# A change to a kernel

A Trainium2 kernel in raw Bass. Each change is traced through the code before it is run; then its result is given, and at the end why.

## The inputs

The reference program's inputs, by name, type and shape:

~~~text
x: float32 [12500, 64]
src: int32 [400000]
dst: int32 [400000]
edge_attr_64: float32 [400000, 64]
edge_type_16: int32 [400000]
L0_gnn_W: float32 [3, 16, 64, 64]
L0_gnn_W_root: float32 [3, 64, 64]
L0_gnn_bias: float32 [3, 64]
L1_gnn_Wf1: float32 [64, 64]
L1_gnn_bf1: float32 [64]
L1_gnn_Wf2: float32 [64, 64]
L1_gnn_bf2: float32 [64]
L1_gnn_Wl: float32 [64, 64]
L1_gnn_bl: float32 [64]
L1_gnn_gamma: float32 [64]
L1_gnn_beta: float32 [64]
~~~

## The kernel

This version passes the check below. Parts that the changes do not touch are left out, as marked.

~~~python
import concourse.bass as bass
from concourse import mybir
from contextlib import ExitStack
P = 128
N, D, R, E = 12500, 64, 16, 400000
LAYERS = 3
EPS = 1e-5
TILES = -(-N // P)
NP = TILES * P
FULL = N // P
REST = N - FULL * P
C = 5
# ... lines 13 to 28 left out
BANK = 512
# ... lines 30 to 35 left out
def gnn_program(nc, x, src, dst, edge_attr, edge_type, w_rel, w_root, bias,
# ... lines 37 to 46 left out
    with ctx:
# ... lines 48 to 72 left out
        ident = sb("ident", [P, P])
        ones = sb("ones", [P, P])
        before = sb("before", [P, P])
# ... lines 76 to 119 left out
        ps = ctx.enter_context(nc.psum_tensor("ps", [P, 8 * BANK], F32))
        def bank(b, width=BANK):
            return ps[:, b * BANK:b * BANK + width]
# ... lines 123 to 162 left out
        onehot_turned = psem("onehot_turned")
        onehot_t_ready = psem("onehot_t_ready")
# ... lines 165 to 197 left out
        with nc.Block() as block:
# ... lines 199 to 219 left out
            def _(dve):
# ... lines 221 to 227 left out
                nc.vector.tensor_scalar(ident[:, :], iota[:, :], part[:, 0:1], None, ALU.is_equal)
# ... lines 229 to 244 left out
        with nc.Block() as block:
            @block.tensor
            def _(pe):
                nc.tensor.matmul(bank(7), ones[0:1, :], base_f[:, 0:BANK], start=True, stop=True)
                nc.tensor.matmul(bank(6, NG - BANK), ones[0:1, :], base_f[:, BANK:NG], start=True, stop=True)
                for k, w in enumerate((wl_t, wf1_t, wf2_t)):
                    ins = nc.tensor.transpose(ps[0:D, 5 * BANK + k * D:5 * BANK + (k + 1) * D], wraw[:, k, :],
                                              ident[0:D, 0:D])
                ins.then_inc(turned, 1)
                n = 0
                for rows_f in (dst_rows, idx_rows):
                    v = rows_f.rearrange("q (b p c) -> q b p c", b=NB, c=C)
                    for b in range(NB):
                        for c in range(C):
                            if n >= 4:
                                pe.wait_ge(untangled, 1 + n - 3)
                            nc.tensor.transpose(bank(n % 4, GB), v[:, b, :, c], ident[0:GB, 0:GB]).then_inc(turned, 1)
                            n += 1
            @block.vector
            def _(dve):
# ... lines 265 to 269 left out
                for to in (norm, idx):
                    v = to[:, :].rearrange("p (b g c) -> p b g c", b=NB, c=C)
                    for b in range(NB):
                        for c in range(C):
                            dve.wait_ge(turned, n + 2)
                            nc.vector.tensor_copy(v[:, b, :, c], bank(n % 4, GB)).then_inc(untangled, 1)
# ... lines 276 to 279 left out
                nc.vector.tensor_tensor(lv[:, 0:BANK, :], dv[:, 0:BANK, :],
                                        bank(7).unsqueeze(2).to_broadcast([P, BANK, C]), ALU.subtract)
                link(dve, nc.vector.tensor_tensor(lv[:, BANK:NG, :], dv[:, BANK:NG, :],
                                                  bank(6, NG - BANK).unsqueeze(2).to_broadcast([P, NG - BANK, C]),
# ... lines 284 to 328 left out
        def count_pass():
            with nc.Block() as block:
                @block.vector
                def _(dve):
# ... lines 333 to 335 left out
                    def body(i, last):
                        for s in range(SLOTS):
                            if s + 1 < SLOTS:
                                operands(i, s + 1)
                            elif not last:
                                operands(i + 1, 0)
                            n = i * SLOTS + s
                            at = cnt[:, bass.ds(window(dve, i, s), W)]
                            dve.wait_ge(sum_ready, n + 1)
                            dve.wait_ge(sum_taken, n + 2)
                            nc.vector.tensor_tensor(at, at, ps[0:R, s * BANK:s * BANK + W], ALU.add).then_inc(sum_taken, 1)
                    dve.sem_inc(sum_taken, 2)
                    operands(0, 0)
                    with dve.Fori(0, ITERS - 1) as i:
                        body(i, False)
                    body(ITERS - 1, True)
# ... lines 352 to 402 left out
        def layer_pass(layer, first_round):
# ... lines 404 to 406 left out
            with nc.Block() as block:
# ... lines 408 to 427 left out
                def _(dve):
                    dve.sem_inc(sum_taken, SLOTS)
                    dve.sem_inc(filled_done, 1)
                    with dve.Fori(0, ITERS) as i:
                        for s in range(SLOTS):
# ... lines 433 to 457 left out
                            if rank:
                                dve.wait_ge(filled_done, n + 1)
                                nc.vector.tensor_tensor(place[:, :, :], bank(6, C * BK).rearrange(
# ... lines 461 to 470 left out
                            if count or rank:
                                dve.wait_ge(filled_done, n + 1)
                                nc.vector.tensor_tensor(filled[:, :], filled[:, :], bank(7, BK),
# ... lines 474 to 477 left out
                def _(pe):
                    with pe.Fori(0, ITERS) as i:
                        for s in range(SLOTS):
                            n = i * SLOTS + s
                            if count or rank:
                                pe.wait_ge(bucket_ready, n + 1)
                                pe.wait_ge(filled_done, n + 1)
                                if rank:
                                    nc.tensor.matmul(bank(6, C * BK), before_b[:, :], bucket_b[:, :, :].rearrange(
                                        "p c b -> p (c b)"), start=True, stop=False)
                                    for c in range(C - 1):
                                        nc.tensor.matmul(bank(6, C * BK)[:, (c + 1) * BK:C * BK].rearrange(
                                            "p (c b) -> p c b", b=BK), ones_b[:, :], bucket_b[:, c:c + 1, :].to_broadcast(
                                            [P, C - 1 - c, BK]), start=False, stop=(c == C - 2))
                                for c in range(C):
                                    ins = nc.tensor.matmul(bank(7, BK), ones_b[:, :], bucket_b[:, c, :],
                                                           start=(c == 0), stop=(c == C - 1))
                                ins.then_inc(bucket_sums, 1)
                            if first_layer:
                                pe.wait_ge(types_ready, n + 1)
                                for c in range(C):
                                    ins = nc.tensor.transpose(ps[0:R, 2 * BANK + c * P:2 * BANK + (c + 1) * P],
                                                              types[:, s, c, :], ident[:, :])
                                ins.then_inc(types_turned, 1)
                                at = cnt[:, bass.ds(window(pe, i, s), W)]
                                pe.wait_ge(types_t_ready, n + 1)
                                for c in range(C):
                                    ins = nc.tensor.matmul(ps[:, BANK + c * W:BANK + (c + 1) * W], types_t[:, c, :], at,
                                                           start=True, stop=True)
                                ins.then_inc(norms_ready, 1)
                            pe.wait_ge(weights_ready, n + 1)
                            pe.wait_ge(gathered[s], i * (16 * C) + 16 * C)
                            pe.wait_ge(sum_taken, n + SLOTS)
                            for c in range(C):
                                ins = nc.tensor.matmul(ps[0:D, 0:W], rows[:, s, c, :], onehot_w[:, s, c, :],
                                                       start=(c == 0), stop=(c == C - 1))
                            ins.then_inc(sum_ready, 1)
            clear_pass_sems()
        def message_pass(windowed):
            with nc.Block() as block:
                @block.sync
                def _(sp):
                    av = edge_attr.rearrange("(g p c) d -> g p (c d)", p=P, c=C)
                    def body(i, first):
                        for s in range(SLOTS):
                            n = i * SLOTS + s
                            if windowed:
                                row = window(sp, i, s)
                            if not first:
                                sp.wait_ge(scattered[s], i * (16 * C))
                            sp.dma_start(attr[:, s, :, :].rearrange("p c d -> p (c d)"),
                                         av[bass.ds(n, 1), :, :].rearrange("o p f -> p (o f)")
                                         ).then_inc(attr_ready[s], 16)
                            if windowed:
                                sp.dma_start(window_in[:, s, :], wxh[bass.ds(row, W), :]).then_inc(window_ready[s], 16)
                            else:
                                sp.dma_start(idx_ring[:, s, :], dst_idx[:, chunk_cols(i, s)]).then_inc(idx_ready[s], 16)
                            sp.dma_start(slot_ring[:, s, :], etf[:, chunk_cols(i, s)].bitcast(I32)
                                         ).then_inc(slots_ready[s], 16)
                    body(0, True)
                    with sp.Fori(1, ITERS) as i:
                        body(i, False)
                    for s in range(SLOTS):
                        sp.wait_ge(scattered[s], ITERS * 16 * C)
                @block.gpsimd
                def _(pool):
                    def gather(i, s):
                        pool.wait_ge(idx_ready[s], i * 16 + 16)
                        nc.gpsimd.sem_inc(pool_go, 1)
                        for c in range(C):
                            nc.gpsimd.indirect_dma_start(
                                out=rows[:, s, c, :], out_offset=None, in_=wxh,
                                in_offset=bass.IndirectOffsetOnAxis(ap=idx_ring[:, s, c:c + 1], axis=0),
                            ).then_inc(gathered[s], 16)
                    with pool.Fori(0, ITERS) as i:
                        if not windowed:
                            for s in range(SLOTS):
                                gather(i, s)
                        for s in range(SLOTS):
                            pool.wait_ge(slots_ready[s], i * 16 + 16)
                            pool.wait_ge(msg_ready, i * SLOTS + s + 2)
                            nc.gpsimd.sem_inc(pool_go, 1)
                            for c in range(C):
                                nc.gpsimd.indirect_dma_start(
                                    out=bucketed, in_=msgs[:, s, c, :], in_offset=None,
                                    out_offset=bass.IndirectOffsetOnAxis(ap=slot_ring[:, s, c:c + 1], axis=0),
                                ).then_inc(scattered[s], 16)
                @block.tensor
                def _(pe):
                    def turn(i, s):
                        pe.wait_ge(attr_ready[s], i * 16 + 16)
                        nc.tensor.sem_inc(pe_go, 1)
                        for c in range(C):
                            ins = nc.tensor.transpose(ps[0:D, 2 * BANK + c * P:2 * BANK + (c + 1) * P],
                                                      attr[:, s, c, :], ident[:, :])
                        ins.then_inc(attr_turned, 1)
                    def turn_onehot(i, s):
                        if windowed:
                            pe.wait_ge(onehot_made, i * SLOTS + s + 1)
                            nc.tensor.sem_inc(pe_go, 1)
                            for c in range(C):
                                ins = nc.tensor.transpose(ps[0:W, 6 * BANK + c * P:6 * BANK + (c + 1) * P],
                                                          onehot[:, s, c, :], ident[:, :])
                            ins.then_inc(onehot_turned, 1)
                    def hidden(i, s):
                        pe.wait_ge(attr_t_ready, i * SLOTS + s + 1)
                        nc.tensor.sem_inc(pe_go, 1)
                        nc.tensor.matmul(ps[0:D, 4 * BANK:5 * BANK], wf1_t[:, :], attr_t[:, 0:BANK],
                                         start=True, stop=True)
                        nc.tensor.matmul(ps[0:D, 5 * BANK:4 * BANK + GE], wf1_t[:, :], attr_t[:, BANK:GE],
                                         start=True, stop=True).then_inc(hid_ready, 1)
                    def spread_window(i, s):
                        if windowed:
                            pe.wait_ge(onehot_t_ready, i * SLOTS + s + 1)
                            pe.wait_ge(window_ready[s], i * 16 + 16)
                            pe.wait_ge(wrows_ready, i * SLOTS + s + 1)
                            for c in range(C):
                                ins = nc.tensor.matmul(ps[:, c * D:(c + 1) * D], onehot_t[:, c * P:(c + 1) * P],
                                                       window_in[:, s, :], start=True, stop=True)
                            ins.then_inc(wrows_made, 1)
                    def filt(i, s):
                        pe.wait_ge(hid_t_ready, i * SLOTS + s + 1)
                        pe.wait_ge(msg_ready, i * SLOTS + s + 1)
                        for c in range(C):
                            ins = nc.tensor.matmul(ps[:, BANK + c * D:BANK + (c + 1) * D], hid_t[:, c * P:(c + 1) * P],
                                                   wf2_t[:, :], start=True, stop=True)
                        ins.then_inc(filt_ready, 1)
                    def body(i, last):
                        for s in range(SLOTS):
                            hidden(i, s)
                            spread_window(i, s)
                            if s + 1 < SLOTS:
                                turn(i, s + 1)
                                turn_onehot(i, s + 1)
                            elif not last:
# ... lines 613 to 621 stand in the diff
                def _(act):
                    act.sem_inc(wrows_ready, 1)
                    with act.Fori(0, ITERS) as i:
                        for s in range(SLOTS):
                            n = i * SLOTS + s
                            act.wait_ge(attr_turned, n + 1)
                            nc.scalar.copy(attr_t[:, :], ps[0:D, 2 * BANK:2 * BANK + GE]).then_inc(attr_t_ready, 1)
                            if windowed:
                                act.wait_ge(onehot_turned, n + 1)
                                nc.scalar.copy(onehot_t[:, :], ps[0:W, 6 * BANK:6 * BANK + GE]
                                               ).then_inc(onehot_t_ready, 1)
                            act.wait_ge(hid_ready, n + 1)
                            nc.scalar.activation(hid_t[0:D, :], ps[0:D, 4 * BANK:4 * BANK + GE], ACT.Silu,
                                                 bias=bf1_sb[:, 0:1]).then_inc(hid_t_ready, 1)
                            if windowed:
                                act.wait_ge(wrows_made, n + 1)
                                nc.scalar.copy(rows[:, s].rearrange("p c d -> p (c d)"), ps[:, 0:C * D]
                                               ).then_inc(wrows_ready, 1)
                @block.vector
                def _(dve):
                    def window_onehot(i, s):
                        if windowed:
                            make_onehot(i, s, False).then_inc(onehot_made, 1)
                    def body(i, first, last):
                        for s in range(SLOTS):
                            n = i * SLOTS + s
                            if s + 1 < SLOTS:
                                window_onehot(i, s + 1)
                            elif not last:
                                window_onehot(i + 1, 0)
                            nc.vector.tensor_scalar(lo_i[:, s, :], idx[:, chunk_cols(i, s)], 4, P - 1,
                                                    ALU.logical_shift_right, ALU.bitwise_and).then_inc(lo_made, 1)
                            if not first:
                                dve.wait_ge(scattered[s], i * (16 * C))
                            dve.wait_ge(lo_made, n + 1)
                            nc.vector.tensor_copy(msgs[:, s, :, D], lo_i[:, s, :])
                            dve.wait_ge(filt_ready, n + 1)
                            if windowed:
                                dve.wait_ge(wrows_ready, n + 2)
                            else:
                                dve.wait_ge(gathered[s], i * (16 * C) + 16 * C)
                            nc.vector.tensor_tensor(msgs[:, s, :, 0:D], ps[:, BANK:BANK + C * D].rearrange(
                                "p (c d) -> p c d", c=C), rows[:, s], ALU.mult).then_inc(msg_ready, 1)
                    dve.sem_inc(msg_ready, 1)
                    window_onehot(0, 0)
                    body(0, True, False)
                    with dve.Fori(1, ITERS - 1) as i:
                        body(i, False, False)
                    body(ITERS - 1, False, True)
            clear_pass_sems()
        def bucket_plan():
            flat = x1[:, :, :].rearrange("p t d -> p (t d)")
            thr = flat[:, 0:C]
            reach = flat[:, C:C + C * BK].rearrange("p (c b) -> p c b", c=C)
            at = C + C * BK
            whole = flat[:, at:at + BK]
            floor_c = flat[0:BK, at + BK:at + BK + 1]
            groups_c = flat[0:BK, at + BK + 1:at + BK + 2]
            last_c = flat[0:BK, at + BK + 2:at + BK + 3]
            groups_w = flat[0:BK, at + 2 * BK:at + 2 * BK + P]
            at += 2 * BK + P
            part_thr = flat[:, at:at + 1]
            at += 1
            giota_i = flat[0:BK, at:at + NSG].bitcast(I32)
            giota = flat[0:BK, at + NSG:at + 2 * NSG]
            begun = flat[0:BK, at + 2 * NSG:at + 3 * NSG]
            planned = sem("planned")
            with nc.Block() as block:
                @block.gpsimd
                def _(pool):
                    nc.gpsimd.iota(giota_i, pattern=[[1, NSG]], base=0, channel_multiplier=0).then_inc(iota_done, 1)
                @block.vector
                def _(dve):
                    link(dve, nc.vector.tensor_scalar(thr, iota[:, 0:C], float(GE), float(GE), ALU.mult, ALU.add))
                    link(dve, nc.vector.tensor_scalar(part_thr, part[:, :], float(GE * C), None,
                                                      ALU.mult))
                    link(dve, nc.vector.tensor_scalar(thr, thr, part_thr, None, ALU.add))
                    link(dve, nc.vector.tensor_tensor(reach, filled[:, :].unsqueeze(1).to_broadcast([P, C, BK]),
                                                      thr.unsqueeze(2).to_broadcast([P, C, BK]), ALU.is_ge))
                    link(dve, nc.vector.tensor_reduce(whole, reach.rearrange("p c b -> p b c"), axis=AX.X, op=ALU.add))
                    dve.sem_inc(planned, 1)
# ... lines 703 to 733 left out
        def bucket_pass():
            with nc.Block() as block:
# ... lines 736 to 755 left out
                def _(dve):
# ... lines 757 to 761 left out
                    def body(i, last):
                        for s in range(SITER):
                            if s + 1 < SITER:
                                place_onehot(i, s + 1)
                            elif not last:
                                place_onehot(i + 1, 0)
                            n = i * SITER + s
                            node = dve.value_load(base_s[0:1, bass.ds(n, 1)], min_val=0, max_val=NP - P)
                            at = agg[:, bass.ds(node, P)]
                            dve.wait_ge(sum_ready, n + 1)
                            dve.wait_ge(sum_taken, n + SITER)
                            nc.vector.tensor_tensor(at, at, ps[0:D, s * BANK:s * BANK + P], ALU.add).then_inc(sum_taken, 1)
                    dve.sem_inc(sum_taken, SITER)
                    place_onehot(0, 0)
                    with dve.Fori(0, NSG // SITER - 1) as i:
                        body(i, False)
                    body(NSG // SITER - 1, True)
# ... lines 779 to 825 left out
        def build(layer, centred):
            rel = layer < LAYERS
            last = 2
# ... lines 829 to 836 left out
            with nc.Block() as block:
                @block.scalar
                def _(act):
                    act.sem_inc(evac_s, 2)
                    with act.Fori(0, TILES // 2) as i:
                        for k in range(2):
# ... lines 843 to 851 left out
                            if rel:
                                act.wait_ge(tile_prod, t + 1)
                                act.wait_ge(tile_stored[k], i * 16 + 16)
                                nc.scalar.copy(rel_out[:, k, BANK:2 * BANK],
                                               bank(2 * k + 1)).then_inc(evac_s, 1)
                @block.vector
                def _(dve):
# ... lines 859 to 861 left out
                    with dve.Fori(0, TILES // 2) as i:
                        for k in range(2):
# ... lines 864 to 871 left out
                            nc.vector.tensor_copy(rel_out[:, k, 0:min(width, BANK)],
                                                  bank(2 * k, min(width, BANK)))
# ... lines 874 to 880 left out
                def _(pe):
                    ahead = 2 if centred else 0
                    with pe.Fori(0, TILES // 2) as i:
                        for k in range(2):
                            t = i * 2 + k
                            if centred:
                                pe.wait_ge(tile_in, t + 1)
                                nc.tensor.sem_inc(pe_go, 1)
                                nc.tensor.transpose(ps[0:D, (6 + k) * BANK:(6 + k) * BANK + P], rows_in[:, k, :],
                                                    ident[:, :]).then_inc(tile_turned, 1)
                            pe.wait_ge(tile_feat, t + 1 + ahead)
                            pe.wait_ge(evac_v, t + 1)
                            if rel:
                                pe.wait_ge(evac_s, t + 1)
                                for b in range(2):
                                    nc.tensor.matmul(bank(2 * k + b), feat[0:D, k, :],
# ... lines 897 to 900 left out
                            else:
                                nc.tensor.matmul(bank(2 * k, D), feat[:, k, :], wl_t[:, :],
# ... lines 903 to 918 left out
        def rows_of_agg(to, plus):
            with nc.Block() as block:
# ... lines 921 to 928 left out
                def _(pe):
                    with pe.Fori(0, TILES // 2) as i:
                        for k in range(2):
# ... lines 932 to 934 left out
                            nc.tensor.transpose(bank(k, D), feat[0:D, k, :], ident[0:D, 0:D]).then_inc(tile_turned, 1)
                @block.vector
                def _(dve):
                    dve.sem_inc(evac_v, 2)
                    with dve.Fori(0, TILES // 2) as i:
                        for k in range(2):
# ... lines 941 to 943 left out
                            if plus is None:
                                ins = nc.vector.tensor_copy(dst_ap, bank(k, D))
                            else:
                                ins = nc.vector.tensor_tensor(dst_ap, plus[:, bass.ds(t, 1), :].rearrange(
                                    "p o d -> p (o d)"), bank(k, D), ALU.add)
# ... lines 949 to 1028 left out
~~~

## The check

Each version is built for the chip and then run in the instruction-level simulator with its race detector on. The run must end, and the outputs must be finite and agree with the reference within bounds. A version can fail by a data race, a semaphore race, a deadlock, NaN or inf, wrong values, a read of memory that it has not written, or a refusal by the build. The simulator fills memory that was never written with NaN and refuses most reads of bytes that still belong to an earlier tile.

## Change 1, to the kernel above

~~~diff
--- before.py
+++ after.py
@@ -613,9 +613,13 @@
                                 turn(i + 1, 0)
                                 turn_onehot(i + 1, 0)
                             filt(i, s)
+                    def dense(n):
+                        for _ in range(n):
+                            nc.tensor.matmul(bank(7)[:, P:2 * P], ident[:, :], ident[:, :], start=True, stop=True)
                     turn(0, 0)
                     turn_onehot(0, 0)
                     with pe.Fori(0, ITERS - 1) as i:
+                        dense(12)
                         body(i, False)
                     body(ITERS - 1, True)
                 @block.scalar
~~~

### Trace

1. The diff has one hunk in the TensorE block of `message_pass`. It adds `dense(n)`, which issues `n` fp32 matmuls `ident.T @ ident` into `bank(7)[:, P:2 * P]` with `start=True, stop=True`, and calls `dense(12)` at the head of every `pe.Fori(0, ITERS - 1)` trip, before `body(i, False)`. Touched: PSUM bank 7, SBUF `ident`. No semaphore is incremented or waited on.

2. Address of the new write. `bank(7)` is `ps[:, 3584:4096]`, so the slice is `ps[:, 3712:3840]`, all 128 partitions, columns 128 to 255 of bank 7. The output is 128 fp32 columns inside one bank, both operands are SBUF, K = M = N = 128. `ident` was written by `tensor_scalar(ident[:, :], ...)` in an earlier block, before any pass. The operands are legal and initialised.

3. Who else uses bank 7 in this block? `GE`: with `E = 400000`, `C = 5`, and `av` grouped as `(g p c)`, a group has 128 × 5 = 640 edges; `ps[0:D, 5 * BANK:4 * BANK + GE]` is then 128 columns wide, consistent with `GE` = 640. The definition is left out. `turn_onehot` writes `ps[0:W, 6 * BANK + c * P:...]` for c = 0..4: columns 3072 to 3711. Chunk c = 4 is 3584 to 3711, columns 0 to 127 of bank 7. ScalarE reads `ps[0:W, 6 * BANK:6 * BANK + GE]`, columns 3072 to 3711, so it reads bank 7, partitions 0..W−1.

4. Do the bytes overlap? The copy ends at 3711, `dense` begins at 3712. They are disjoint, so no data is overwritten. `start=True` clears written-bits over bank 7, but every writer there overwrites without accumulating (transposes, `start=True` matmuls), so the values in columns 0 to 127 survive. Values stay right if timing is safe.

5. Do they share a bank × quadrant at the same time? The Trainium skill, "PSUM — Partial Sum Buffer", states that a TensorE write and a ScalarE read of one bank × quadrant collide even at disjoint columns, and that PSUM must be guarded by bank, not by address. `dense` covers all four quadrants; the copy covers at least quadrant 0. The question is whether a semaphore orders them.

6. Trip i = 0, windowed. PE issues `turn(0, 0)`, then `turn_onehot(0, 0)`, whose last transpose does `then_inc(onehot_turned, 1)`: value 1. The next PE instructions are the 12 `dense` matmuls, with no wait before them. ScalarE, n = 0: `act.wait_ge(attr_turned, 1)`, copy of `attr_t`, `act.wait_ge(onehot_turned, 1)`, then the copy out of banks 6 and 7 with `then_inc(onehot_t_ready, 1)`. PE first waits on that copy in `spread_window(0, 0)` with `pe.wait_ge(onehot_t_ready, 1)`, which comes after `dense(12)` and `hidden(0, 0)`. ScalarE waits for nothing that follows `dense` before its copy: `onehot_turned` fires on the transpose that precedes it. The 12 writes to bank 7 and the ScalarE read of bank 7 are unordered in both directions.

7. Middle trip i = k, m = k·SLOTS. The previous body ended with `turn(k, 0)`, `turn_onehot(k, 0)` (`onehot_turned` = m + 1), then `filt(k − 1, SLOTS − 1)`, which waits `hid_t_ready` ≥ m and `msg_ready` ≥ m. `hid_t_ready` = m comes from ScalarE's Silu for n = m − 1, which precedes the onehot copy for n = m in ScalarE's program. `msg_ready` ≥ m means the VectorE multiply for n = m − 2, older still. Neither wait covers the copy for n = m, so `dense` again runs free against it. The same holds on the last loop trip, i = ITERS − 2; `body(ITERS - 1, True)` has no `dense`.

8. In the original, the next bank-7 write after a copy is `turn_onehot` for n + 1, issued after `spread_window` waited `onehot_t_ready` ≥ n + 1. That wait is the guard `dense` stands outside.

9. Non-windowed pass: `turn_onehot` and the onehot copy are skipped; ScalarE reads banks 2–3 and 4–5, VectorE bank 1. Bank 7 belongs to PE alone there, and that call is clean. The call sites of `message_pass` are left out; the `windowed` path is fully built in the printed code.

10. Semaphores: no count or wait value changes, and `dense` waits on nothing, so no cycle and no ambiguous wait can arise. The PSUM allocation is unchanged.

11. Weighing: build, values, initialisation and semaphores close. The open fault is the unordered TensorE write and ScalarE read of bank 7, quadrant 0, present on the first loop trip of a windowed `message_pass` and every trip after. The forecast is a PSUM bank conflict reported as a data race. The extra matmuls are clock-warming filler in a kernel still meant to be right.

Verdict before the run: it fails with a data race (chance of passing: 10 in 100).

### Result

The version failed with a data race.

~~~text
PsumBankConflict: PSUM bank conflict (core 0): Activation READ(ps) and the earlier PE WRITE(ps) both use PSUM bank 7, partitions 0-31, and nothing orders them: the earlier instruction is PE instruction #29479 and engine Activation is only synchronized with PE instructions through #29470.
Prior Instruction I-6850 :  PE Matmult out=[dt.float32@ps_set+3712:[[4096, 128], [1, 128]]] in=[dt.float32@ident_set:[[128, 128], [1, 128]], dt.float32@ident_set:[[128, 128], [1, 128]]] start_tensor_calc=True stop_tensor_calc=True tile_size=(128, 128) tile_position=(0, 0) 
Current Instruction I-7213 : ACT TensorCopy wait:S[onehot_turned]>=R[Activation_tmp_7208] out=[dt.float32@onehot_t_set:[[640, 64], [1, 640]]] in=[dt.float32@ps_set+3072:[[4096, 64], [1, 640]]]  update:S[onehot_t_ready]++1
~~~

## Trying a fix

Steps 5 to 8 found this: PE #29479 is a `dense` write at `ps` 3712, the Activation read at 3072 is the copy signalling `onehot_t_ready`, and #29470 bounds what `onehot_turned` covers. Windowed trips need a wait for that copy before `dense`; non-windowed passes never increment it.

~~~diff
--- before.py
+++ after.py
@@ -620,4 +620,6 @@
                     turn_onehot(0, 0)
                     with pe.Fori(0, ITERS - 1) as i:
+                        if windowed:
+                            pe.wait_ge(onehot_t_ready, i * SLOTS + 1)
                         dense(12)
                         body(i, False)
~~~

The wait puts the copy for edge slot `i * SLOTS` before `dense`; the next copy needs an `onehot_turned` increment that TensorE issues after `dense`. A deadlock is the new risk, but the awaited copy depends only on transposes and earlier work already issued. The same count is awaited again in `spread_window`, and the following increment comes after both waits. No space changes, so a pass is likely. Chance of passing: 92 in 100.

The patched version passed the check.

The pass confirms that the added wait orders `dense` in the windowed path and causes no deadlock; the patched version was not run on a chip. It cures the fault and keeps all 12 matmuls, but in windowed loop trips `dense(12)`, and `hidden(i, 0)` after it, no longer overlap ScalarE's copy into `onehot_t` for slot 0. Bank 5 from column 2688 is another place: `filt` already awaits the previous `Silu` there. That was not run.

## Why change 1 failed

The Trainium skill, "PSUM — Partial Sum Buffer", decides the case: two engines must not use one bank × quadrant at once, even at disjoint columns. In the original kernel, `spread_window` waits on `onehot_t_ready` before the next `turn_onehot` writes bank 7.

A chip would be harmed too (not run): where the accesses overlap in time, the same page gives a `PSUM_COLLISION` error and wrong data for the reader.

The trace in hindsight. Steps 3 and 5 to 8 decided it, and they hold.

Step 3 inferred `GE` = 640 with its definition left out; the copy's count in the message confirms it. Step 5 left `W` open; the message shows 64 partitions, so the copy shares two quadrants with `dense`, of which the first is reported. Step 9 lacked the call sites; the copy waiting on `onehot_turned` shows that the windowed path runs. The message does not name the trip. Step 4's claim that values survive agrees with the patched version, which keeps the same columns and passed.

To carry over. When filler matmuls are aimed at unused PSUM columns, compute which banks and quadrants every other engine's reads and writes in that block span, including accesses wider than 512 columns that spill into the next bank. Then find a wait that orders the filler after the previous such access to that bank × quadrant and an increment that orders it before the next.
